# Slot-table build in the token phase: shared tile one-hots on VectorE, weight rows moved from GpSimd to ScalarE

A Trainium2 kernel in raw Bass, reviewed for correctness before it was run.

## The reference

~~~python
import numpy as np
import jax
import jax.numpy as jnp
def _softmax(x, axis=-1):
    return jax.nn.softmax(x, axis=axis)
def _gelu(x):
    return jax.nn.gelu(x, approximate=True)
def _silu(x):
    return jax.nn.silu(x)
def _sigmoid(x):
    return jax.nn.sigmoid(x)
def _layernorm(x, axis=-1, eps=1e-05):
    m = jnp.mean(x, axis=axis, keepdims=True)
    v = jnp.var(x, axis=axis, keepdims=True)
    return (x - m) / jnp.sqrt(v + eps)
def _scatter_add(tgt, idx, src, axis=0):
    return tgt.at[idx].add(src)
def _segment_sum(src, seg, n):
    return jax.ops.segment_sum(src, seg, n)
kernel_name = 'mk_gnn_ffn_d1_gnn_r8_1b2186'
def setup_inputs(seed: int=0):
    np.random.seed(seed)
    _w = jnp.asarray
    def _rec_inputs():
        import jax
        import jax.numpy as jnp
        _gk = jax.random.key(seed)
        x = -0.0002117 + 1 * jax.random.normal(jax.random.fold_in(_gk, 1), (6250, 256), jnp.float32)
        src = jax.random.randint(jax.random.fold_in(_gk, 2), (100000,), 0, 6250, jnp.int32)
        dst = jax.random.randint(jax.random.fold_in(_gk, 3), (100000,), 0, 6250, jnp.int32)
        _o = jnp.argsort(dst, stable=True)
        src = src[_o]
        dst = dst[_o]
        return (x, src, dst)
    x, src, dst = _rec_inputs()
    def _L0_gnn_setup():
        import jax, jax.numpy as jnp
        import numpy as np
        NEG = -1000.0
        SLOPE = 0.01
        N_NODES, N_EDGES, D_IN, D_OUT, N_HEADS = (12500, 200000, 256, 64, 4)
        key = jax.random.key(seed)
        k0, k1, k2, k3, k4 = jax.random.split(key, 5)
        h = jax.random.normal(k0, (N_NODES, D_IN), jnp.float32)
        src = jax.random.randint(k1, (N_EDGES,), 0, N_NODES)
        dst = jax.random.randint(k2, (N_EDGES,), 0, N_NODES)
        W = jax.random.normal(k3, (N_HEADS, D_IN, D_OUT), jnp.float32) / np.sqrt(D_IN)
        att = jax.random.normal(k4, (N_HEADS, 2 * D_OUT), jnp.float32) / np.sqrt(2.0 * D_OUT)
        return {'h': h, 'W': W, 'att': att, 'src': src, 'dst': dst}
    _L0_gnn_all = _L0_gnn_setup()
    _L0_gnn_in = {k: v for k, v in _L0_gnn_all.items() if k in ('W', 'att')}
    del _L0_gnn_all
    def _L0_ffn_setup():
        import jax, jax.numpy as jnp
        import numpy as np
        E = 8
        K = 2
        D = 256
        H = 512
        DOUT = 256
        EPS = 1e-05
        key = jax.random.key(seed)
        ks = jax.random.split(key, 9)
        s = 0.02
        return {'x': jax.random.normal(ks[0], (4, 1024, D), jnp.float32), 'gamma': 1.0 + 0.05 * jax.random.normal(ks[1], (D,), jnp.float32), 'beta': 0.05 * jax.random.normal(ks[2], (D,), jnp.float32), 'Wr': 0.01 * jax.random.normal(ks[3], (D, E), jnp.float32), 'br': jnp.zeros((E,), jnp.float32), 'W1': s * jax.random.normal(ks[4], (E, D, H), jnp.float32), 'b1': s * jax.random.normal(ks[5], (E, H), jnp.float32), 'W2': s * jax.random.normal(ks[6], (E, H, DOUT), jnp.float32), 'b2': s * jax.random.normal(ks[7], (E, DOUT), jnp.float32)}
    _L0_ffn_all = _L0_ffn_setup()
    _L0_ffn_in = {k: v for k, v in _L0_ffn_all.items() if k in ('gamma', 'beta', 'Wr', 'br', 'W1', 'b1', 'W2', 'b2')}
    del _L0_ffn_all
    return {'x': x, 'src': src, 'dst': dst, 'L0_gnn_W': _L0_gnn_in['W'], 'L0_gnn_att': _L0_gnn_in['att'], 'L0_ffn_gamma': _L0_ffn_in['gamma'], 'L0_ffn_beta': _L0_ffn_in['beta'], 'L0_ffn_Wr': _L0_ffn_in['Wr'], 'L0_ffn_br': _L0_ffn_in['br'], 'L0_ffn_W1': _L0_ffn_in['W1'], 'L0_ffn_b1': _L0_ffn_in['b1'], 'L0_ffn_W2': _L0_ffn_in['W2'], 'L0_ffn_b2': _L0_ffn_in['b2']}
def reference(x, src, dst, L0_gnn_W, L0_gnn_att, L0_ffn_gamma, L0_ffn_beta, L0_ffn_Wr, L0_ffn_br, L0_ffn_W1, L0_ffn_b1, L0_ffn_W2, L0_ffn_b2):
    import jax
    import jax.numpy as jnp
    def _L0_gnn_ref(h, W, att, src, dst):
        import jax, jax.numpy as jnp
        import numpy as np
        NEG = -1000.0
        SLOPE = 0.01
        N_NODES, N_EDGES, D_IN, D_OUT, N_HEADS = (12500, 200000, 256, 64, 4)
        N = h.shape[0]
        H, _, F = W.shape
        z = jnp.einsum('nd,hdf->nhf', h, W)
        a_src, a_dst = (att[:, :F], att[:, F:])
        es = jnp.einsum('nhf,hf->nh', z, a_src)
        ed = jnp.einsum('nhf,hf->nh', z, a_dst)
        e = jax.nn.leaky_relu(es[src] + ed[dst], SLOPE)
        e = jnp.where(e == 0.0, NEG, e)
        m = jax.ops.segment_max(e, dst, num_segments=N)
        m = jnp.where(jnp.isfinite(m), m, 0.0)
        ex = jnp.exp(e - m[dst])
        denom = jax.ops.segment_sum(ex, dst, num_segments=N)
        safe = jnp.where(denom[dst] > 0.0, denom[dst], 1.0)
        alpha = ex / safe
        out = jax.ops.segment_sum(alpha[:, :, None] * z[src], dst, num_segments=N)
        return out.reshape(N, H * F)
    def _L0_ffn_ref(x, gamma, beta, Wr, br, W1, b1, W2, b2):
        import jax, jax.numpy as jnp
        import numpy as np
        E = 8
        K = 2
        D = 256
        H = 512
        DOUT = 256
        EPS = 1e-05
        mu = jnp.mean(x, axis=-1, keepdims=True)
        var = jnp.mean(jnp.square(x - mu), axis=-1, keepdims=True)
        xn = (x - mu) * jax.lax.rsqrt(var + EPS) * gamma + beta
        logits = jnp.einsum('bsd,de->bse', xn, Wr) + br
        top_vals, top_idx = jax.lax.top_k(logits, K)
        w = jax.nn.softmax(top_vals, axis=-1)
        w_full = jnp.einsum('bsk,bske->bse', w, jax.nn.one_hot(top_idx, E, dtype=w.dtype))
        y = jnp.zeros(x.shape[:-1] + (DOUT,), x.dtype)
        for e in range(E):
            h = jax.nn.gelu(jnp.einsum('bsd,dh->bsh', xn, W1[e]) + b1[e], approximate=False)
            y_e = jnp.einsum('bsh,hd->bsd', h, W2[e]) + b2[e]
            y = y + y_e * w_full[..., e, None]
        return y
    x = x + _L0_gnn_ref(_layernorm(x, axis=-1), L0_gnn_W, L0_gnn_att, src, dst)
    x = x + _L0_ffn_ref(_layernorm(x, axis=-1)[None], L0_ffn_gamma, L0_ffn_beta, L0_ffn_Wr, L0_ffn_br, L0_ffn_W1, L0_ffn_b1, L0_ffn_W2, L0_ffn_b2)[0]
    return x
_drawn_inputs = setup_inputs
def setup_inputs(seed=0):
    import zlib
    import numpy as np
    out = dict(_drawn_inputs(seed))
    spreads = {'L0_ffn_br': (0.0, 0.1)}
    factors = {'L0_ffn_gamma': 6.339, 'L0_ffn_beta': 5.221, 'L0_ffn_b1': 8.0, 'L0_ffn_b2': 4.402}
    for name, (base, spread) in spreads.items():
        noise = np.random.default_rng([zlib.crc32(name.encode()), seed]).standard_normal(out[name].shape)
        drawn = base * np.exp(spread * noise) if base else spread * noise
        out[name] = jnp.asarray(drawn.astype(out[name].dtype))
    for name, factor in factors.items():
        out[name] = (out[name] * factor).astype(out[name].dtype)
    return out
~~~

## The kernel before

This version passed the check below.

Parts that the change does not touch are left out, as marked.

~~~python
from contextlib import ExitStack
import concourse.bass as bass
from concourse import mybir
P = 128
F32 = mybir.dt.float32
I32 = mybir.dt.int32
ALU = mybir.AluOpType
ACT = mybir.ActivationFunctionType
AX_X = mybir.AxisListType.X
DVE_ONLY = (mybir.EngineType.DVE,)
PE_ONLY = (mybir.EngineType.PE,)
WHY_IN_RANGE = "the table is clamped on the chip to the buffer's range"
N_NODES, N_EDGES = 6250, 100000
D = 256
HEADS, HD = 4, 64
HB = HD + 1
ROW = HEADS * HB + HEADS
E, TOPK, HID = 8, 2, 512
NT = -(-N_NODES // P) + 1
NP = NT * P
PAD_ROW = (NT - 1) * P
ET = -(-N_EDGES // P)
PAD_DST = 8191
SB = 32
NB = -(-(ET + NT - 2) // SB)
NB += NB % 2
STEPS = NB * SB
SJ = -(-(STEPS + 1) // P)
SP = SJ * P
ST_ = (TOPK * N_NODES + E * (P - 1)) // P
XB = 4
ST_ += -ST_ % XB
STX = ST_ + XB
SLOTS = ST_ * P
BIG = 1e30
EPS = 1e-5
SLOPE, NEG = 0.01, -1000.0
class Chain:
    def __init__(self, eng, sem, base=0):
        self.eng, self.sem, self.base, self.n = eng, sem, base, 0
    def __call__(self, ins):
        self.n += 1
        ins.then_inc(self.sem, 1)
        self.eng.wait_ge(self.sem, self.base + self.n)
class Mem:
    def __init__(self, nc, ctx):
        self.nc, self.ctx = nc, ctx
    def sb(self, name, shape, dt=F32):
        return self.ctx.enter_context(self.nc.sbuf_tensor(name, shape, dt))
    def ps(self, name, shape):
        return self.ctx.enter_context(self.nc.psum_tensor(name, shape, F32))
    def sem(self, name):
        return self.ctx.enter_context(self.nc.semaphore(name))
    def sems(self, name, n):
        return [self.sem(f"{name}{i}") for i in range(n)]
def constants_phase(nc, K):
    with ExitStack() as ctx:
        m = Mem(nc, ctx)
        made = m.sem("const_made")
        block = ctx.enter_context(nc.Block())
        @block.gpsimd
        def _(pool):
            link = Chain(pool, made)
            link(nc.gpsimd.memset(K["ident"][:], 0.0))
            link(nc.gpsimd.affine_select(out=K["ident"][:], in_=K["ident"][:], compare_op=ALU.not_equal, fill=1.0,
                                         base=0, pattern=[[-1, P]], channel_multiplier=1))
            link(nc.gpsimd.iota(K["iota_row"][:], pattern=[[1, P]], base=0, channel_multiplier=0,
                                allow_small_or_imprecise_dtypes=True))
            link(nc.gpsimd.iota(K["iota_col"][:], pattern=[[0, 1]], base=0, channel_multiplier=1,
                                allow_small_or_imprecise_dtypes=True))
            link(nc.gpsimd.memset(K["ones"][:], 1.0))
            link(nc.gpsimd.memset(K["eps"][:], EPS))
def step_table_phase(nc, K, dram, src, dst):
    CH = ET // 2
    with ExitStack() as ctx:
        m = Mem(nc, ctx)
        ends = m.sb("tile_ends", [1, 2, ET], I32)
        tiles = m.sb("tile_ends_node_tile", [1, 2, ET])
        row = m.sb("cum_and_shift", [1, 2, ET])
        cb = m.sb("cum_and_shift_all", [P, 2, ET])
        one_row = m.sb("one_row", [1, ET])
        junk = m.sb("junk", [P, ET])
        iota_e = m.sb("iota_e", [P, ET])
        s_col = m.sb("s_col", [P, SJ])
        e_col, d_col, n_col = m.sb("e_col", [P, SJ]), m.sb("d_col", [P, SJ]), m.sb("n_col", [P, SJ])
# ... lines 86 to 99 left out
        turned, copied, rep_in = m.sem("turned"), m.sem("turn_copied"), m.sem("flags_rep_in")
        ctx.enter_context(nc.allow_non_contiguous_dma(reason="one word for an edge tile or a step, once"))
        block = ctx.enter_context(nc.Block())
        e_dram, n_dram, flag_dram = dram["step_edge_tile"], dram["step_node_tile"], dram["flags"]
        @block.sync
        def _(sp):
# ... lines 106 to 112 left out
            for at in (0, SP + 1):
                sp.dma_start(e_dram[at:at + 1].rearrange("(a b) -> a b", b=1), last_tile[:]).then_inc(tbl_out, 16)
            sp.dma_start(n_dram[0:SP].rearrange("(j p) -> p j", p=P), n_int[:]).then_inc(tbl_out, 16)
            sp.wait_ge(tbl_out, 64)
# ... lines 117 to 131 left out
        def _(pool):
            nc.gpsimd.iota(iota_e[:], pattern=[[1, ET]], base=0, channel_multiplier=0,
                           allow_small_or_imprecise_dtypes=True).then_inc(pool_c, 1)
            nc.gpsimd.iota(s_col[:], pattern=[[P, SJ]], base=0, channel_multiplier=1,
                           allow_small_or_imprecise_dtypes=True).then_inc(pool_c, 1)
            nc.gpsimd.memset(last_tile[:], ET - 1).then_inc(pool_c, 1)
            pool.wait_ge(idx_in, 48)
            pool.wait_ge(e_done, 1)
# ... lines 140 to 163 left out
        def _(dve):
# ... lines 165 to 173 left out
            link(v.tensor_tensor(row[0:1, 1, :], row[0:1, 0, :], row[0:1, 1, :], ALU.subtract))
            v.tensor_tensor(row[0:1, 1, :], row[0:1, 1, :], tiles[0:1, 0, :], ALU.subtract).then_inc(row_done, 1)
            dve.wait_ge(bc_done, 1)
            for a in range(2):
# ... lines 178 to 206 left out
def chain_table_phase(nc, K):
    with ExitStack() as ctx:
# ... lines 209 to 214 left out
        def _(pe):
            pe.wait_ge(first_done, 1)
            nc.tensor.matmul(pf[:, 0:NB], K["ones"][0:1, :], first[:], start=True, stop=True).then_inc(f_bc, 1)
        @block.vector
        def _(dve):
# ... lines 220 to 228 left out
def mean_and_rstd(nc, dve, link, stats, mean, rstd, tmp, var_ready, std_ready, n):
# ... lines 230 to 238 left out
    link(v.tensor_tensor(tmp, tmp, half[:, :, 1, 2], ALU.add))
    v.tensor_scalar(rstd, tmp, 1.0 / D, None, ALU.mult).then_inc(var_ready, 1)
    dve.wait_ge(std_ready, n)
    link(v.reciprocal(rstd, rstd))
def node_phase(nc, K, dram, x, W, att):
    ZC = HEADS * HD
    CHUNKS = 5
    TC = NT // CHUNKS
    ZT = TC // 2
    with ExitStack() as ctx:
# ... lines 249 to 285 left out
        def _(pool):
            nc.gpsimd.memset(K["acc"][:], 0.0).then_inc(acc_zero, 1)
            pool.wait_ge(acc_zero, 1)
        @block.tensor
        def _(pe):
            pe.wait_ge(w_s, 16 * (HEADS + 1))
            pe.wait_ge(K["setup"], 1)
            nc.tensor.matmul(a_ps[:], K["ones"][0:1, :], att_in[:], start=True, stop=True).then_inc(att_bc, 1)
            pe.wait_ge(w_ready, 1)
            def turn(t, u):
# ... lines 296 to 316 left out
        def _(act):
            act.wait_ge(var_ready, 1)
            nc.scalar.activation(rstd[:], rstd[:], ACT.Sqrt, bias=K["eps"][:, 0:1]).then_inc(std_ready, 1)
            act.wait_ge(ln_ready, 1)
            def normalise(t, u):
# ... lines 322 to 337 left out
        def _(dve):
# ... lines 339 to 352 left out
            for c in range(CHUNKS):
                dve.wait_ge(x_in[c], 16)
                with dve.Fori(0, 2) as i:
                    for q in range(ZT):
                        t = i * ZT + (c * TC + q)
# ... lines 358 to 363 left out
            def take_rows(i):
                for u in range(2):
                    if not isinstance(i, int):
                        dve.wait_ge(z_out[u], i * 16)
                    for q in range(ZT):
# ... lines 369 to 374 left out
                        v.tensor_copy(K["ed"][:, bass.ds(t, 1), :].rearrange("p a h -> p (a h)"),
                                      z_ps[:, b, ZC + HEADS:ZC + 2 * HEADS]).then_inc(z_free, 1)
                    dve.wait_ge(zch, i * (2 * TC) + (2 * (u + 1) * ZT))
                    dve.sem_inc(z_copied, 1)
            take_rows(0)
            with dve.Fori(1, CHUNKS) as i:
                take_rows(i)
            dve.wait_ge(z_free, NT + 2)
def lasting(nc, ctx):
    m = Mem(nc, ctx)
    return {
        "ident": m.sb("ident", [P, P]), "iota_row": m.sb("iota_row", [P, P]), "iota_col": m.sb("iota_col", [P, 1]),
        "ones": m.sb("ones", [P, P]), "eps": m.sb("eps", [P, 1]), "setup": m.sem("setup"),
        "acc": m.sb("acc", [P, NT, HEADS * HB]),
    }
def graph_tables(nc, ctx):
    m = Mem(nc, ctx)
    return {
        "step_node": m.sb("step_node", [1, 1 + STEPS + SB], I32),
        "loc_dst": m.sb("loc_dst", [P, SP]),
        "src_idx": m.sb("src_idx", [P, SP], I32),
        "reset_fwd": m.sb("reset_fwd", [P, NB, P]),
        "reset_bwd": m.sb("reset_bwd", [P, NB, P]),
        "whole": m.sb("whole", [P, 2, NB]),
        "goes_on": m.sb("goes_on", [1, NB]), "first_node": m.sb("first_node", [P, NB]),
        "ed": m.sb("ed", [P, NT, HEADS]),
    }
def expert_buffers(nc, ctx):
    m = Mem(nc, ctx)
    return {
        "w1": m.sb("w1_all", [P, 2, E * HID]), "w2": m.sb("w2_all", [P, 4, E * D]),
        "b1": m.sb("b1_all", [P, E * HID]), "b2": m.sb("b2_all", [P, E * D]), "weights_in": m.sem("weights_in"),
        "tile_expert": m.sb("tile_expert", [1, STX], I32),
        "slot_token": m.sb("slot_token", [P, STX], I32), "slot_weight": m.sb("slot_weight", [P, STX]),
    }
def edge_phase(nc, K, dram):
    G4 = SB // 4
    S8 = SB // 8
    HK = HEADS * (SB + 1)
    YG = 4
    Y = 2 * YG
    GROUPS = SB // YG
    with ExitStack() as ctx:
# ... lines 418 to 451 left out
        BUILD = {0: (1, 3), 4: (2, 0), 6: (2, 1), 7: (2, 2)}
        SCORES, MAXIMA, CHAINS, ENTER, FIRST = 2, 3, 4, 5, 7
        TURN = {0: (1, "D2 D3 T4 T5"), 1: (1, "D4 T6 D5 T7"), 2: (1, "D6 D7"),
                5: (2, "T0 T1"), 6: (2, "D0 D1"), 7: (2, "T2 T3")}
        T_SCORES, T_ENDS, T_ENTER, T_WEIGHTS = 3, 4, 5, 6
# ... lines 457 to 460 left out
        def _(pool):
            Q = SB // 4
# ... lines 463 to 588 left out
        def _(dve):
            v = nc.vector
            PER = 14
            def reset(o, b):
                return K[("reset_fwd", "reset_bwd")[o]][:, bass.ds(b, 1), :].rearrange("p a i -> p (a i)")
            def build_onehots(b, u, g):
                loc = K["loc_dst"][:, bass.ds(b * SB + g * 8, 8)]
                v.tensor_tensor(onehot[:, u, g * 8:(g + 1) * 8, :],
                                loc.unsqueeze(2).broadcast_to([P, 8, P]),
                                K["iota_row"][:].unsqueeze(1).broadcast_to([P, 8, P]),
                                ALU.is_equal).then_inc(oh_built, 1)
            def scores(b, u, link, gathered):
                link(v.tensor_copy(whole_now[:], K["whole"][:, :, bass.ds(b, 1)].rearrange("p o b -> p (o b)")))
# ... lines 602 to 635 left out
            def exponents(b, link):
# ... lines 637 to 643 left out
                dve.wait_ge(g_done, b + 1)
                v.tensor_scalar(g4[:], g4[:], 1.0, None, ALU.subtract).then_inc(gm_ready, 1)
                link(v.tensor_tensor(top, fwd[:], bwd[:], ALU.max))
                v.tensor_tensor(top, e_ps[:, 0:P], top, ALU.subtract).then_inc(x_ready, 1)
            def first_scale(b, link):
                dve.wait_ge(gm_bc, b + 1)
                link(v.tensor_scalar(node_scale[:], small[:, 0:HEADS], K["first_node"][:, bass.ds(b, 1)], 1.0,
                                     ALU.mult, ALU.add))
            def move_last(b, u, node, linked):
# ... lines 653 to 655 left out
                dve.wait_ge(dmain, linked)
            def load_nodes(at, n):
                return nc.values_load_multi_w_load_instructions(
                    K["step_node"][0:1, bass.ds(at, n)], engines=DVE_ONLY, min_val=0, max_val=NT - 1,
                    skip_runtime_bounds_check_because=WHY_IN_RANGE)[1]
            def weigh(b, u, g):
                dve.wait_ge(mm_done, b * SB + (g + 1) * YG)
                ks = slice(g * YG, (g + 1) * YG)
                v.tensor_tensor(y[:, g % 2].rearrange("p s (h f) -> p s h f", h=HEADS),
                                rows[:, u, ks, 0:HEADS * HB].rearrange("p s (h f) -> p s h f", h=HEADS),
                                wt[:, u, :, ks].rearrange("p h s -> p s h").unsqueeze(3)
                                .broadcast_to([P, YG, HEADS, HB]), ALU.mult).then_inc(y_ready, 1)
                if g % 2 and g > 2:
                    dve.sem_inc(rows_free, 1)
            def move_changed(b, u, nodes, at, first, last):
                for j in range(first, last):
                    with dve.If(nodes[j - at] == nodes[j + 1 - at]):
                        dve.sem_inc(sums_ok, 1)
                    with dve.Else():
# ... lines 675 to 679 left out
                        dve.drain().then_inc(sums_ok, 1)
            def settle(b, u, g, nodes, at):
                first, last = g * YG - 1, (g + 1) * YG - 1
                with dve.If(nodes[first - at] == nodes[last - at]):
# ... lines 684 to 740 left out
            for g in range(3):
                build_onehots(1, 1, g)
            with dve.Fori(0, NB // 2 - 1) as i:
                for u in range(2):
                    steps(i * 2 + u, u, 2, i * (16 * SB) + 16 * SB * (u + 1))
            steps(NB - 2, 0, 1, 16 * SB * (NB // 2))
            steps(NB - 1, 1, 0, None)
            move_last(NB, 1, load_nodes(NB * SB, 1)[0], NB * 2 + 1)
def token_phase(nc, K, M, dram, x, gamma, beta, Wr, br, W1, b1, W2, b2, out):
    CHUNKS = 10
    TC = NT // CHUNKS
    NR = NT * E
    KT = TOPK * NT
    acc = K["acc"]
    with ExitStack() as ctx:
        m = Mem(nc, ctx)
        xin = m.sb("x_chunk", [P, 2, TC, D])
        stats, mean, rstd, tmp = (m.sb("stats2", [P, NT, 6]), m.sb("mean2", [P, NT]), m.sb("rstd2", [P, NT]),
                                  m.sb("ln_tmp2", [P, NT]))
        den, den2 = m.sb("den", [P, NT, HEADS]), m.sb("den2", [P, NT, HEADS])
        att, shift = m.sb("att_out", [P, 2, TC, D]), m.sb("ln_shift", [P, NT])
        gam, bet, br_b = m.sb("gamma_b", [P, D]), m.sb("beta_b", [P, D]), m.sb("br_b", [P, E])
        wr = m.sb("wr", [P, 2, E])
        xT = m.sb("xT2", [P, 2, TC, 2 * P])
        lg, lg2 = m.sb("logits", [P, NT, E]), m.sb("logits2", [P, NT, E])
        iota_e, valid = m.sb("iota_expert", [P, E]), m.sb("valid", [P, NT])
        tok_f = m.sb("token_f", [P, NT])
        best, which = m.sb("best", [P, TOPK, NT]), m.sb("which", [P, TOPK, NT])
        oh, cand = m.sb("expert_oh", [P, TOPK, NT, E]), m.sb("cand", [P, NT, E])
        tot, inc, keep = m.sb("tot", [P, E, KT]), m.sb("inc", [P, E, KT]), m.sb("keep", [P, E, KT])
        jt, gt = m.sb("jt", [P, ST_]), m.sb("gt", [P, E, ST_])
        ntl, ctl, base = m.sb("ntiles", [P, E]), m.sb("cum_tiles", [P, E]), m.sb("slot_base", [P, E])
        rank = m.sb("rank", [P, TOPK, NT, E])
        pos, pos_i = m.sb("pos", [P, TOPK, NT]), m.sb("pos_i", [P, TOPK, NT], I32)
        wgt = m.sb("wgt", [P, TOPK, NT])
        hi, lo, w_of = m.sb("slot_hi", [P, NT, TOPK]), m.sb("slot_lo", [P, NT, TOPK]), m.sb("w_of", [P, NT, TOPK])
        id1, pad1, free = m.sb("token_plus_1", [P, NT]), m.sb("pad_plus_1", [P, 1]), m.sb("free_slot", [P, STX])
        before = m.sb("before", [P, P])
        exp_f = att[0:1].rearrange("a u t d -> a (u t d)")[:, 0:STX * E].rearrange("a (t e) -> a t e", e=E)
        jrow = m.sb("tile_row", [P, STX])
        exp_s = m.sb("tile_expert_s", [1, STX])
        QC = TC * TOPK
        place = [att[:, u].rearrange("p t (a n) -> p (t a) n", n=P) for u in range(2)]
        in_tile = [flat[:, 0:QC * 2 * STX].rearrange("p (q s) -> p q s", q=QC)
                   for flat in (xin[:].rearrange("p u t d -> p (u t d)"), xT[:].rearrange("p u t n -> p (u t n)"))]
        t_ps, l_ps, r_ps = m.ps("t2_ps", [P, 2, 512]), m.ps("l_ps", [P, 2, 512]), m.ps("r_ps", [P, 4, 512])
        small_in, w_in, x_in, x_used = m.sem("small_in"), M["weights_in"], m.sems("x2_in", 2), m.sem("x_used")
        dch, x1_done, x1_out, made = m.sem("dve_t"), m.sem("x1_done"), m.sem("x1_out"), m.sem("made")
        st_done, var_ready, std_ready, ach = m.sem("st_done"), m.sem("var2"), m.sem("std2"), m.sem("att_ch")
        xn_out, xt_done, xt_cp = m.sems("xn2_out", 2), m.sem("xt2_done"), m.sem("xt2_cp")
        l_done, l_free, ex_in, ex_out = m.sem("l_done"), m.sem("l_free"), m.sem("ex_in"), m.sem("ex_out")
        oh_done, r_done, slots_known = m.sem("oh_done"), m.sem("r_done"), m.sem("slots_known")
        ids_built, w_built, sel_used = m.sem("ids_built"), m.sem("w_built"), m.sem("sel_used")
        ln_ready, ln1_done, ln2_done = m.sem("ln_ready"), m.sem("ln1_done"), m.sem("ln2_done")
        gb, norm_c = m.sem("gb"), m.sem("norm_c")
        block = ctx.enter_context(nc.Block())
        TWOS = -(-TC // 2)
        def tile(t):
            return acc[:, bass.ds(t, 1), 0:D].rearrange("p a f -> p (a f)")
        def twos(m):
            return range(2 * m, min(2 * m + 2, TC))
        @block.sync
        def _(sp):
            for u in range(2):
                sp.dma_start(xin[:, u], x[u * TC * P:(u + 1) * TC * P, :].rearrange("(t p) d -> p t d", p=P)
                             ).then_inc(x_in[u], 16)
            for o, a in ((gam, gamma), (bet, beta), (br_b, br)):
                sp.dma_start(o[:], a.rearrange("(o d) -> o d", o=1).broadcast_to([P, a.shape[0]])
                             ).then_inc(small_in, 16)
            sp.dma_start(wr[:], Wr.rearrange("(k p) e -> p k e", p=P)).then_inc(small_in, 16)
# ... lines 811 to 818 left out
            for c in range(CHUNKS - 2, CHUNKS):
                sp.wait_ge(x_used, c + 1)
                store_x1(c)
            with sp.Fori(0, CHUNKS // 2) as i:
                for u in range(2):
                    sp.wait_ge(norm_c, i * 2 + (u + 1))
                    sp.dma_start(dram["xn"][bass.ds((i * 2 + u) * (TC * P), TC * P), :]
                                 .rearrange("(t p) d -> p t d", p=P), xin[:, u]).then_inc(xn_out[u], 16)
            for u in range(2):
                sp.wait_ge(xn_out[u], 16 * (CHUNKS // 2))
            sp.wait_ge(x1_out, 16 * CHUNKS)
        @block.gpsimd
        def _(pool):
            g = nc.gpsimd
            link = Chain(pool, gb)
            kw = dict(allow_small_or_imprecise_dtypes=True)
            link(g.iota(iota_e[:], pattern=[[1, E]], base=0, channel_multiplier=0, **kw))
            link(g.iota(tok_f[:], pattern=[[P, NT]], base=0, channel_multiplier=1, **kw))
            link(g.iota(jt[:], pattern=[[P, ST_]], base=0, channel_multiplier=0, **kw))
            link(g.iota(jrow[:], pattern=[[1, STX]], base=0, channel_multiplier=0, **kw))
            link(g.memset(keep[:], 1.0))
            link(g.memset(keep[:, :, 0:1], 0.0))
            link(g.affine_select(out=before[:], in_=K["ones"][:], compare_op=ALU.is_gt, fill=0.0, base=0,
                                 pattern=[[1, P]], channel_multiplier=-1))
            pool.sem_inc(made, 1)
            pool.wait_ge(slots_known, 1)
            def weights_in_tile(i):
                for u in range(2):
                    if not isinstance(i, int):
                        pool.wait_ge(sel_used, i * 2 + (u - 1))
                    for t in range(TC):
                        for k in range(TOPK):
                            at = i * (2 * TC) + (u * TC + t)
                            ins = g.tensor_scalar(in_tile[u][:, t * TOPK + k, STX:2 * STX], jrow[:],
                                                  hi[:, bass.ds(at, 1), k], w_of[:, bass.ds(at, 1), k],
                                                  ALU.is_equal, ALU.mult)
                    ins.then_inc(w_built, 1)
            weights_in_tile(0)
            with pool.Fori(1, CHUNKS // 2) as i:
                weights_in_tile(i)
        @block.tensor
        def _(pe):
            pe.wait_ge(small_in, 64)
            with pe.Fori(0, CHUNKS // 2) as i:
                for u in range(2):
                    c = i * 2 + u
                    pe.wait_ge(norm_c, c + 1)
                    for n in range(TWOS):
                        pe.wait_ge(xt_cp, c * TWOS + (n + 1))
                        for q, t in enumerate(twos(n)):
                            for k in range(2):
                                mm = nc.tensor.transpose(
# ... lines 871 to 879 left out
                    mm.then_inc(l_done, 1)
            pe.wait_ge(oh_done, 1)
            pe.wait_ge(made, 1)
            for k in range(TOPK):
                rhs = oh[:, k].rearrange("p t e -> p (t e)")
                nc.tensor.matmul(r_ps[:, k, 0:NR], before[:], rhs, start=True, stop=True)
                mm = nc.tensor.matmul(r_ps[:, 2 + k, 0:NR], K["ones"][:], rhs, start=True, stop=True)
            mm.then_inc(r_done, 1)
            def slot_tables(i, start):
                for u in range(2):
                    pe.wait_ge(ids_built, i * 2 + (u + 1))
                    pe.wait_ge(w_built, i * 2 + (u + 1))
                    for q in range(QC):
                        mm = nc.tensor.matmul(l_ps[:, 0, 0:2 * STX], place[u][:, q, :], in_tile[u][:, q, :],
                                              start=(start and u == 0 and q == 0), stop=True, skip_group_check=True)
                    mm.then_inc(sel_used, 1)
            slot_tables(0, True)
            with pe.Fori(1, CHUNKS // 2) as i:
                slot_tables(i, False)
        @block.scalar
        def _(act):
            act.sem_inc(xt_cp, 2)
            for n in range(2):
                act.wait_ge(var_ready, n + 1)
                nc.scalar.activation(rstd[:], rstd[:], ACT.Sqrt, bias=K["eps"][:, 0:1]).then_inc(std_ready, 1)
                act.wait_ge(ln_ready, n + 1)
                if n == 0:
# ... lines 907 to 910 left out
                    for k in range(4):
                        act.dma_start(M["w2"][:, k].rearrange("p (e h) -> p e h", e=E),
                                      W2[:, k * P:(k + 1) * P, :].rearrange("e p h -> p e h")).then_inc(w_in, 16)
                    act.dma_start(M["b1"][:], b1.rearrange("(o e) h -> o (e h)", o=1).broadcast_to([P, E * HID])
                                  ).then_inc(w_in, 16)
                    act.dma_start(M["b2"][:], b2.rearrange("(o e) h -> o (e h)", o=1).broadcast_to([P, E * D])
                                  ).then_inc(w_in, 16)
                    with act.Fori(0, CHUNKS) as c:
                        for q in range(TC):
                            t = c * TC + q
                            nc.scalar.activation(tile(t), tile(t), ACT.Identity, bias=shift[:, bass.ds(t, 1)],
                                                 scale=rstd[:, bass.ds(t, 1)]).then_inc(ln1_done, 1)
            def normalise(c, u):
                act.wait_ge(ach, c + (CHUNKS - 1))
                for q in range(TC):
                    t = c * TC + q
                    nc.scalar.activation(att[:, u, q], tile(t), ACT.Identity, bias=shift[:, bass.ds(t, 1)],
                                         scale=rstd[:, bass.ds(t, 1)]).then_inc(ln2_done, 1)
            def copy_turned(c, u):
                act.wait_ge(l_free, c + 1)
# ... lines 931 to 934 left out
                                   t_ps[:, (u * TWOS + n) % 2, 0:len(ts) * 2 * P]).then_inc(xt_cp, 1)
            normalise(0, 0)
            normalise(1, 1)
            copy_turned(0, 0)
            with act.Fori(1, CHUNKS // 2) as i:
                normalise(i * 2, 0)
                copy_turned(i * 2 - 1, 1)
                normalise(i * 2 + 1, 1)
                copy_turned(i * 2, 0)
            copy_turned(CHUNKS - 1, 1)
            act.wait_ge(ex_in, 1)
            nc.scalar.activation(wgt[:, 1, :], wgt[:, 1, :], ACT.Exp).then_inc(ex_out, 1)
            act.wait_ge(w_in, 16 * 8)
        @block.vector
        def _(dve):
            v = nc.vector
            link = Chain(dve, dch)
            dve.sem_inc(l_free, 2)
            d_in = acc[:].rearrange("p t (h f) -> p t h f", h=HEADS)[:, :, :, HD]
            link(v.tensor_scalar(den2[:], d_in, 0.0, None, ALU.is_le))
            link(v.tensor_tensor(den[:], d_in, den2[:], ALU.add))
            link(v.reciprocal(den[:], den[:]))
            def stats_of(t):
                v.bn_stats(stats[:, bass.ds(t, 1), :].rearrange("p a c -> p (a c)"), tile(t)).then_inc(st_done, 1)
            def rows_of(c):
                return acc[:, bass.ds(c * TC, TC)]
            def layer_norm(n):
                dve.wait_ge(st_done, n * NT)
                mean_and_rstd(nc, dve, link, stats[:], mean[:], rstd[:], tmp[:], var_ready, std_ready, n)
                v.scalar_tensor_tensor(out=shift[:], in0=mean[:], scalar=-1.0, in1=rstd[:], op0=ALU.mult, op1=ALU.mult
                                       ).then_inc(ln_ready, 1)
            with dve.Fori(0, CHUNKS // 2) as i:
                for u in range(2):
                    c = i * 2 + u
                    v.tensor_tensor(att[:, u].rearrange("p t (h f) -> p (t h) f", h=HEADS),
                                    rows_of(c).rearrange("p t (h f) -> p (t h) f", h=HEADS)[:, :, 0:HD],
                                    den[:, bass.ds(c * TC, TC), :].rearrange("p t h -> p (t h)").unsqueeze(2)
                                    .broadcast_to([P, TC * HEADS, HD]), ALU.mult).then_inc(ach, 1)
                    dve.wait_ge(ach, c + 1)
                    dve.wait_ge(x_in[u], i * 16 + 16)
# ... lines 975 to 978 left out
            layer_norm(1)
            with dve.Fori(0, CHUNKS) as c:
                for q in range(TC):
                    dve.wait_ge(ln1_done, c * TC + (q + 1))
# ... lines 983 to 995 left out
            def take_logits(c, u):
                dve.wait_ge(l_done, c + 1)
                v.tensor_tensor(lg[:, bass.ds(c * TC, TC), :], l_ps[:, u, 0:TC * E].rearrange("p (t e) -> p t e", e=E),
                                br_b[:].unsqueeze(1).broadcast_to([P, TC, E]), ALU.add).then_inc(l_free, 1)
            scale_and_shift(0, 0)
            scale_and_shift(1, 1)
# ... lines 1002 to 1008 left out
            dve.wait_ge(made, 1)
            ie = iota_e[:].unsqueeze(1).broadcast_to([P, NT, E])
            link(v.tensor_scalar(valid[:], tok_f[:], float(N_NODES), None, ALU.is_lt))
            for k in range(TOPK):
                src_l = (lg, lg2)[k]
                bk, wk = best[:, k].unsqueeze(2), which[:, k].unsqueeze(2)
                link(v.tensor_reduce(best[:, k], src_l[:], AX_X, ALU.max))
                link(v.tensor_tensor(cand[:], src_l[:], bk.broadcast_to([P, NT, E]), ALU.is_equal))
                link(v.tensor_scalar(cand[:], cand[:], 1.0, -float(E), ALU.subtract, ALU.mult))
                link(v.tensor_tensor(cand[:], cand[:], ie, ALU.add))
                link(v.tensor_reduce(which[:, k], cand[:], AX_X, ALU.min))
                link(v.tensor_tensor(oh[:, k], ie, wk.broadcast_to([P, NT, E]), ALU.is_equal))
                if k == 0:
                    link(v.tensor_scalar(cand[:], oh[:, 0], -BIG, None, ALU.mult))
                    link(v.tensor_tensor(lg2[:], lg[:], cand[:], ALU.add))
                link(v.tensor_tensor(oh[:, k], oh[:, k], valid[:].unsqueeze(2).broadcast_to([P, NT, E]), ALU.mult))
            dve.sem_inc(oh_done, 1)
            v.tensor_tensor(wgt[:, 1, :], best[:, 1, :], best[:, 0, :], ALU.subtract).then_inc(ex_in, 1)
            dve.wait_ge(ex_out, 1)
            link(v.tensor_scalar(wgt[:, 0, :], wgt[:, 1, :], 1.0, None, ALU.add))
            link(v.reciprocal(wgt[:, 0, :], wgt[:, 0, :]))
            link(v.tensor_tensor(wgt[:, 1, :], wgt[:, 1, :], wgt[:, 0, :], ALU.mult))
            dve.wait_ge(r_done, 1)
            for k in range(TOPK):
                link(v.tensor_copy(tot[:, :, k * NT:(k + 1) * NT],
                                   r_ps[:, 2 + k, 0:NR].rearrange("p (t e) -> p e t", e=E)))
            fl = "p e s -> p (e s)"
            link(v.tensor_tensor_scan(inc[:].rearrange(fl), keep[:].rearrange(fl), tot[:].rearrange(fl), 0.0,
                                      ALU.mult, ALU.add))
            link(v.tensor_tensor(gt[:], inc[:, :, KT - 1:KT].broadcast_to([P, E, ST_]),
                                 jt[:].unsqueeze(1).broadcast_to([P, E, ST_]), ALU.is_gt))
            link(v.tensor_reduce(ntl[:], gt[:], AX_X, ALU.add))
            link(v.tensor_tensor_scan(ctl[:], K["ones"][:, 0:E], ntl[:], 0.0, ALU.mult, ALU.add))
            link(v.tensor_tensor(base[:], ctl[:], ntl[:], ALU.subtract))
            link(v.tensor_scalar(base[:], base[:], float(P), None, ALU.mult))
            link(v.tensor_tensor(inc[:], inc[:], tot[:], ALU.subtract))
            link(v.tensor_tensor(inc[:], inc[:], base[:].unsqueeze(2).broadcast_to([P, E, KT]), ALU.add))
            for k in range(TOPK):
                link(v.tensor_tensor(rank[:, k], r_ps[:, k, 0:NR].rearrange("p (t e) -> p t e", e=E),
                                     inc[:, :, k * NT:(k + 1) * NT].rearrange("p e t -> p t e"), ALU.add))
            link(v.tensor_tensor(rank[:], rank[:], oh[:], ALU.mult))
            link(v.tensor_reduce(pos[:], rank[:], AX_X, ALU.add))
            link(v.tensor_tensor(exp_f, ctl[0:1].unsqueeze(1).broadcast_to([1, STX, E]),
                                 jrow[0:1].unsqueeze(2).broadcast_to([1, STX, E]), ALU.is_le))
            link(v.tensor_reduce(exp_s[:], exp_f, AX_X, ALU.add))
            link(v.tensor_scalar(M["tile_expert"][:], exp_s[:], float(E - 1), None, ALU.min))
            link(v.tensor_scalar(tmp[:], valid[:], 0.0, float(STX * P), ALU.is_equal, ALU.mult))
            link(v.tensor_tensor(pos[:], pos[:], tmp[:].unsqueeze(1).broadcast_to([P, TOPK, NT]), ALU.add))
            link(v.tensor_copy(pos_i[:], pos[:]))
            link(v.tensor_scalar(pos_i[:], pos_i[:], 7, None, ALU.arith_shift_right))
            link(v.tensor_copy(hi[:].rearrange("p t k -> p k t"), pos_i[:]))
            link(v.scalar_tensor_tensor(out=lo[:].rearrange("p t k -> p k t"), in0=hi[:].rearrange("p t k -> p k t"),
                                        scalar=-float(P), in1=pos[:], op0=ALU.mult, op1=ALU.add))
            link(v.tensor_copy(w_of[:].rearrange("p t k -> p k t"), wgt[:]))
            link(v.tensor_scalar(id1[:], tok_f[:], 1.0, None, ALU.add))
            link(v.tensor_scalar(pad1[:], K["iota_col"][:, 0:1], float(PAD_ROW + 1), None, ALU.add))
            for u in range(2):
                dve.wait_ge(xn_out[u], 16 * (CHUNKS // 2))
            dve.sem_inc(slots_known, 1)
            def tokens_in_tile(i):
                for u in range(2):
                    if not isinstance(i, int):
                        dve.wait_ge(sel_used, i * 2 + (u - 1))
                    at = i * (2 * TC) + u * TC
                    v.tensor_tensor(place[u], lo[:, bass.ds(at, TC), :].rearrange("p t k -> p (t k)").unsqueeze(2)
                                    .broadcast_to([P, QC, P]),
                                    K["iota_row"][:].unsqueeze(1).broadcast_to([P, QC, P]), ALU.is_equal)
                    for t in range(TC):
                        for k in range(TOPK):
                            ins = v.tensor_scalar(in_tile[u][:, t * TOPK + k, 0:STX], jrow[:],
                                                  hi[:, bass.ds(at + t, 1), k], id1[:, bass.ds(at + t, 1)],
                                                  ALU.is_equal, ALU.mult)
                    ins.then_inc(ids_built, 1)
            tokens_in_tile(0)
            with dve.Fori(1, CHUNKS // 2) as i:
                tokens_in_tile(i)
            dve.wait_ge(sel_used, CHUNKS)
            link(v.tensor_scalar(free[:], l_ps[:, 0, 0:STX], 0.0, pad1[:, 0:1], ALU.is_equal, ALU.mult))
            link(v.scalar_tensor_tensor(out=free[:], in0=l_ps[:, 0, 0:STX], scalar=-1.0, in1=free[:], op0=ALU.add,
                                        op1=ALU.add))
            link(v.tensor_copy(M["slot_token"][:], free[:]))
            link(v.tensor_copy(M["slot_weight"][:], l_ps[:, 0, STX:2 * STX]))
def expert_phase(nc, K, M, dram, out):
    tok, wgt = M["slot_token"], M["slot_weight"]
    with ExitStack() as ctx:
# ... lines 1094 to 1106 left out
        block = ctx.enter_context(nc.Block())
        @block.gpsimd
        def _(pool):
            g = nc.gpsimd
            def gather(t, u, n):
                g.tensor_copy(g_idx[:, u:u + 1], tok[:, bass.ds(t, 1)]).then_inc(ic, 1)
# ... lines 1113 to 1191 left out
        def _(dve):
# ... lines 1193 to 1211 left out
            with dve.Fori(0, ST_ // XB) as i:
                ex = experts(i * XB, XB + 1)
                for u in range(XB):
# ... lines 1215 to 1224 left out
                    dve.wait_ge(y_ps_free, t + 3)
                    v.tensor_scalar(ysb[:, u], ysb[:, u], wgt[:, bass.ds(t, 1)], None, ALU.mult).then_inc(ysb_done, 1)
def build(nc, x, src, dst, W, att, gamma, beta, Wr, br, W1, b1, W2, b2, out):
    def scratch(name, shape, dt):
        return nc.dram_tensor(name, shape, dt, kind="Internal").ap()
# ... lines 1230 to 1234 left out
    with ExitStack() as ctx:
        K = lasting(nc, ctx)
# ... lines 1237 to 1243 left out
        M = expert_buffers(nc, ctx)
        token_phase(nc, K, M, dram, x, gamma, beta, Wr, br, W1, b1, W2, b2, out)
        expert_phase(nc, K, M, dram, out)
def kernel(x, src, dst, L0_gnn_W, L0_gnn_att, L0_ffn_gamma, L0_ffn_beta, L0_ffn_Wr, L0_ffn_br, L0_ffn_W1,
# ... lines 1248 to 1264 left out
    args = [nc.dram_tensor(name, a.shape, mybir.dt.from_np(a.dtype), kind="ExternalInput").ap()
            for name, a in arrays.items()]
    out = nc.dram_tensor("out", (NP, D), F32, kind="ExternalOutput").ap()
# ... lines 1268 to 1271 left out
~~~

## The change

The slot tables need, for each token pick, a row that is one-hot over slot tiles, scaled once by the token id and once by the routing weight. The old code built each row separately, with VectorE making the id half and GpSimd the weight half. The new code has VectorE build the one-hots of ten picks in one wide compare and scale them by the ids in one wide multiply. ScalarE scales the same one-hots by the weights with `ACT.Identity` and a per-partition scale, and the one-hots reuse the memory of `inc` and `keep`, whose work is finished by then.

~~~diff
--- before.py
+++ after.py
@@ -69,8 +69,9 @@
             link(nc.gpsimd.iota(K["iota_col"][:], pattern=[[0, 1]], base=0, channel_multiplier=1,
                                 allow_small_or_imprecise_dtypes=True))
             link(nc.gpsimd.memset(K["ones"][:], 1.0))
             link(nc.gpsimd.memset(K["eps"][:], EPS))
+            link(nc.gpsimd.memset(K["zero"][:], 0.0))
 def step_table_phase(nc, K, dram, src, dst):
     CH = ET // 2
     with ExitStack() as ctx:
         m = Mem(nc, ctx)
@@ -383,9 +384,9 @@
 def lasting(nc, ctx):
     m = Mem(nc, ctx)
     return {
         "ident": m.sb("ident", [P, P]), "iota_row": m.sb("iota_row", [P, P]), "iota_col": m.sb("iota_col", [P, 1]),
-        "ones": m.sb("ones", [P, P]), "eps": m.sb("eps", [P, 1]), "setup": m.sem("setup"),
+        "ones": m.sb("ones", [P, P]), "eps": m.sb("eps", [P, 1]), "zero": m.sb("zero", [P, 1]), "setup": m.sem("setup"),
         "acc": m.sb("acc", [P, NT, HEADS * HB]),
     }
 def graph_tables(nc, ctx):
     m = Mem(nc, ctx)
@@ -766,21 +767,23 @@
         iota_e, valid = m.sb("iota_expert", [P, E]), m.sb("valid", [P, NT])
         tok_f = m.sb("token_f", [P, NT])
         best, which = m.sb("best", [P, TOPK, NT]), m.sb("which", [P, TOPK, NT])
         oh, cand = m.sb("expert_oh", [P, TOPK, NT, E]), m.sb("cand", [P, NT, E])
-        tot, inc, keep = m.sb("tot", [P, E, KT]), m.sb("inc", [P, E, KT]), m.sb("keep", [P, E, KT])
+        tot, running = m.sb("tot", [P, E, KT]), m.sb("running", [P, 2, E, KT])
+        inc, keep = running[:, 0], running[:, 1]
         jt, gt = m.sb("jt", [P, ST_]), m.sb("gt", [P, E, ST_])
         ntl, ctl, base = m.sb("ntiles", [P, E]), m.sb("cum_tiles", [P, E]), m.sb("slot_base", [P, E])
         rank = m.sb("rank", [P, TOPK, NT, E])
         pos, pos_i = m.sb("pos", [P, TOPK, NT]), m.sb("pos_i", [P, TOPK, NT], I32)
         wgt = m.sb("wgt", [P, TOPK, NT])
         hi, lo, w_of = m.sb("slot_hi", [P, NT, TOPK]), m.sb("slot_lo", [P, NT, TOPK]), m.sb("w_of", [P, NT, TOPK])
-        id1, pad1, free = m.sb("token_plus_1", [P, NT]), m.sb("pad_plus_1", [P, 1]), m.sb("free_slot", [P, STX])
+        id1, pad1, free = m.sb("token_plus_1", [P, NT, TOPK]), m.sb("pad_plus_1", [P, 1]), m.sb("free_slot", [P, STX])
         before = m.sb("before", [P, P])
         exp_f = att[0:1].rearrange("a u t d -> a (u t d)")[:, 0:STX * E].rearrange("a (t e) -> a t e", e=E)
         jrow = m.sb("tile_row", [P, STX])
         exp_s = m.sb("tile_expert_s", [1, STX])
         QC = TC * TOPK
+        tile_is = running[:].rearrange("p a e s -> p (a e s)")[:, 0:QC * STX].rearrange("p (q s) -> p q s", q=QC)
         place = [att[:, u].rearrange("p t (a n) -> p (t a) n", n=P) for u in range(2)]
         in_tile = [flat[:, 0:QC * 2 * STX].rearrange("p (q s) -> p q s", q=QC)
                    for flat in (xin[:].rearrange("p u t d -> p (u t d)"), xT[:].rearrange("p u t n -> p (u t n)"))]
         t_ps, l_ps, r_ps = m.ps("t2_ps", [P, 2, 512]), m.ps("l_ps", [P, 2, 512]), m.ps("r_ps", [P, 4, 512])
@@ -788,9 +791,9 @@
         dch, x1_done, x1_out, made = m.sem("dve_t"), m.sem("x1_done"), m.sem("x1_out"), m.sem("made")
         st_done, var_ready, std_ready, ach = m.sem("st_done"), m.sem("var2"), m.sem("std2"), m.sem("att_ch")
         xn_out, xt_done, xt_cp = m.sems("xn2_out", 2), m.sem("xt2_done"), m.sem("xt2_cp")
         l_done, l_free, ex_in, ex_out = m.sem("l_done"), m.sem("l_free"), m.sem("ex_in"), m.sem("ex_out")
-        oh_done, r_done, slots_known = m.sem("oh_done"), m.sem("r_done"), m.sem("slots_known")
+        oh_done, r_done, tile_oh = m.sem("oh_done"), m.sem("r_done"), m.sem("tile_one_hots")
         ids_built, w_built, sel_used = m.sem("ids_built"), m.sem("w_built"), m.sem("sel_used")
         ln_ready, ln1_done, ln2_done = m.sem("ln_ready"), m.sem("ln1_done"), m.sem("ln2_done")
         gb, norm_c = m.sem("gb"), m.sem("norm_c")
         block = ctx.enter_context(nc.Block())
@@ -835,28 +838,13 @@
             link(g.iota(iota_e[:], pattern=[[1, E]], base=0, channel_multiplier=0, **kw))
             link(g.iota(tok_f[:], pattern=[[P, NT]], base=0, channel_multiplier=1, **kw))
             link(g.iota(jt[:], pattern=[[P, ST_]], base=0, channel_multiplier=0, **kw))
             link(g.iota(jrow[:], pattern=[[1, STX]], base=0, channel_multiplier=0, **kw))
-            link(g.memset(keep[:], 1.0))
+            link(g.memset(keep, 1.0))
             link(g.memset(keep[:, :, 0:1], 0.0))
             link(g.affine_select(out=before[:], in_=K["ones"][:], compare_op=ALU.is_gt, fill=0.0, base=0,
                                  pattern=[[1, P]], channel_multiplier=-1))
             pool.sem_inc(made, 1)
-            pool.wait_ge(slots_known, 1)
-            def weights_in_tile(i):
-                for u in range(2):
-                    if not isinstance(i, int):
-                        pool.wait_ge(sel_used, i * 2 + (u - 1))
-                    for t in range(TC):
-                        for k in range(TOPK):
-                            at = i * (2 * TC) + (u * TC + t)
-                            ins = g.tensor_scalar(in_tile[u][:, t * TOPK + k, STX:2 * STX], jrow[:],
-                                                  hi[:, bass.ds(at, 1), k], w_of[:, bass.ds(at, 1), k],
-                                                  ALU.is_equal, ALU.mult)
-                    ins.then_inc(w_built, 1)
-            weights_in_tile(0)
-            with pool.Fori(1, CHUNKS // 2) as i:
-                weights_in_tile(i)
         @block.tensor
         def _(pe):
             pe.wait_ge(small_in, 64)
             with pe.Fori(0, CHUNKS // 2) as i:
@@ -943,8 +931,23 @@
                 copy_turned(i * 2, 0)
             copy_turned(CHUNKS - 1, 1)
             act.wait_ge(ex_in, 1)
             nc.scalar.activation(wgt[:, 1, :], wgt[:, 1, :], ACT.Exp).then_inc(ex_out, 1)
+            def weights_in_tile(i):
+                for u in range(2):
+                    act.wait_ge(tile_oh, i * 2 + (u + 1))
+                    if not isinstance(i, int):
+                        act.wait_ge(sel_used, i * 2 + (u - 1))
+                    for t in range(TC):
+                        for k in range(TOPK):
+                            at = i * (2 * TC) + (u * TC + t)
+                            ins = nc.scalar.activation(in_tile[u][:, t * TOPK + k, STX:2 * STX],
+                                                       tile_is[:, t * TOPK + k, :], ACT.Identity,
+                                                       bias=K["zero"][:, 0:1], scale=w_of[:, bass.ds(at, 1), k])
+                    ins.then_inc(w_built, 1)
+            weights_in_tile(0)
+            with act.Fori(1, CHUNKS // 2) as i:
+                weights_in_tile(i)
             act.wait_ge(w_in, 16 * 8)
         @block.vector
         def _(dve):
             v = nc.vector
@@ -1032,18 +1035,18 @@
             for k in range(TOPK):
                 link(v.tensor_copy(tot[:, :, k * NT:(k + 1) * NT],
                                    r_ps[:, 2 + k, 0:NR].rearrange("p (t e) -> p e t", e=E)))
             fl = "p e s -> p (e s)"
-            link(v.tensor_tensor_scan(inc[:].rearrange(fl), keep[:].rearrange(fl), tot[:].rearrange(fl), 0.0,
+            link(v.tensor_tensor_scan(inc.rearrange(fl), keep.rearrange(fl), tot[:].rearrange(fl), 0.0,
                                       ALU.mult, ALU.add))
             link(v.tensor_tensor(gt[:], inc[:, :, KT - 1:KT].broadcast_to([P, E, ST_]),
                                  jt[:].unsqueeze(1).broadcast_to([P, E, ST_]), ALU.is_gt))
             link(v.tensor_reduce(ntl[:], gt[:], AX_X, ALU.add))
             link(v.tensor_tensor_scan(ctl[:], K["ones"][:, 0:E], ntl[:], 0.0, ALU.mult, ALU.add))
             link(v.tensor_tensor(base[:], ctl[:], ntl[:], ALU.subtract))
             link(v.tensor_scalar(base[:], base[:], float(P), None, ALU.mult))
-            link(v.tensor_tensor(inc[:], inc[:], tot[:], ALU.subtract))
-            link(v.tensor_tensor(inc[:], inc[:], base[:].unsqueeze(2).broadcast_to([P, E, KT]), ALU.add))
+            link(v.tensor_tensor(inc, inc, tot[:], ALU.subtract))
+            link(v.tensor_tensor(inc, inc, base[:].unsqueeze(2).broadcast_to([P, E, KT]), ALU.add))
             for k in range(TOPK):
                 link(v.tensor_tensor(rank[:, k], r_ps[:, k, 0:NR].rearrange("p (t e) -> p t e", e=E),
                                      inc[:, :, k * NT:(k + 1) * NT].rearrange("p e t -> p t e"), ALU.add))
             link(v.tensor_tensor(rank[:], rank[:], oh[:], ALU.mult))
@@ -1059,27 +1062,31 @@
             link(v.tensor_copy(hi[:].rearrange("p t k -> p k t"), pos_i[:]))
             link(v.scalar_tensor_tensor(out=lo[:].rearrange("p t k -> p k t"), in0=hi[:].rearrange("p t k -> p k t"),
                                         scalar=-float(P), in1=pos[:], op0=ALU.mult, op1=ALU.add))
             link(v.tensor_copy(w_of[:].rearrange("p t k -> p k t"), wgt[:]))
-            link(v.tensor_scalar(id1[:], tok_f[:], 1.0, None, ALU.add))
+            link(v.tensor_scalar(id1[:], tok_f[:].unsqueeze(2).broadcast_to([P, NT, TOPK]), 1.0, None, ALU.add))
             link(v.tensor_scalar(pad1[:], K["iota_col"][:, 0:1], float(PAD_ROW + 1), None, ALU.add))
             for u in range(2):
                 dve.wait_ge(xn_out[u], 16 * (CHUNKS // 2))
-            dve.sem_inc(slots_known, 1)
             def tokens_in_tile(i):
                 for u in range(2):
                     if not isinstance(i, int):
                         dve.wait_ge(sel_used, i * 2 + (u - 1))
                     at = i * (2 * TC) + u * TC
-                    v.tensor_tensor(place[u], lo[:, bass.ds(at, TC), :].rearrange("p t k -> p (t k)").unsqueeze(2)
-                                    .broadcast_to([P, QC, P]),
+                    def each(a, width):
+                        return a.unsqueeze(2).broadcast_to([P, QC, width])
+                    v.tensor_tensor(place[u], each(lo[:, bass.ds(at, TC), :].rearrange("p t k -> p (t k)"), P),
                                     K["iota_row"][:].unsqueeze(1).broadcast_to([P, QC, P]), ALU.is_equal)
-                    for t in range(TC):
-                        for k in range(TOPK):
-                            ins = v.tensor_scalar(in_tile[u][:, t * TOPK + k, 0:STX], jrow[:],
-                                                  hi[:, bass.ds(at + t, 1), k], id1[:, bass.ds(at + t, 1)],
-                                                  ALU.is_equal, ALU.mult)
-                    ins.then_inc(ids_built, 1)
+                    if u or not isinstance(i, int):
+                        dve.wait_ge(ids_built, i * 2 + u)
+                        dve.wait_ge(w_built, i * 2 + u)
+                    v.tensor_tensor(tile_is, each(hi[:, bass.ds(at, TC), :].rearrange("p t k -> p (t k)"), STX),
+                                    jrow[:].unsqueeze(1).broadcast_to([P, QC, STX]), ALU.is_equal
+                                    ).then_inc(tile_oh, 1)
+                    dve.wait_ge(tile_oh, i * 2 + (u + 1))
+                    v.tensor_tensor(in_tile[u][:, :, 0:STX], tile_is,
+                                    each(id1[:, bass.ds(at, TC), :].rearrange("p t k -> p (t k)"), STX), ALU.mult
+                                    ).then_inc(ids_built, 1)
             tokens_in_tile(0)
             with dve.Fori(1, CHUNKS // 2) as i:
                 tokens_in_tile(i)
             dve.wait_ge(sel_used, CHUNKS)
~~~

## The check

The check is the build for the chip, then a run in the instruction-level simulator with its race detector on. The run must end, and the outputs must be finite and agree with the reference within bounds. The ways it can end:

A. it passes
B. a data race: two accesses to the same memory (SBUF, PSUM or DRAM) that nothing orders, a PSUM bank conflict among them
C. a semaphore race: a wait that different increments can meet, or an increment or clear that is not ordered with a wait and can change what the wait sees
D. deadlock or hang: instructions wait on each other for ever, whether the build finds the cycle, the simulator stops, or the run times out
E. NaN or inf turns up in an output or on the way
F. wrong values: finite, but they differ from the reference by more than the check allows
G. a read of memory that was never written or still holds another tile's data, or an access out of bounds
H. the build refuses the kernel: no space, an operand or instruction that the hardware rules do not allow, or a check of the builder such as low-precision accumulation
I. the chip stops the program with an error

## The review, before the run

Sizes: `TC` = 5, `QC` = 10, `NT` = 50, `KT` = 100, `ST_` = 108, `STX` = 112. The loops run i = 0 (plain Python) and then `Fori(1, 5)`, which gives ten (i, u) rounds.

**`tile_is`, one buffer with two readers (least trusted).** VectorE writes it, VectorE reads it for the ids and ScalarE reads it for the weights.
- Write to read on VectorE: `dve.wait_ge(tile_oh, i * 2 + (u + 1))` follows the compare. The Trainium skill's "VectorE: DVE Perf Modes" says the pipeline drain alone does not make such a read safe, so this wait is needed, and it is there.
- Write to read on ScalarE: `act.wait_ge(tile_oh, i * 2 + (u + 1))`.
- Reuse: `dve.wait_ge(ids_built, i * 2 + u)` and `dve.wait_ge(w_built, i * 2 + u)`. Each semaphore rises once per round, so before round 2i+u the count is exactly 2i+u when both earlier readers are done. The skipped case (0, 0) has no earlier reader.
- Only the last of ten activations raises `w_built`. ScalarE runs in order, and the old GpSimd and VectorE loops signalled in the same way.

**Aliasing with `running`.** `tile_is` takes 1120 of 1600 words: all of `inc` and 320 words of `keep`. The last read of `inc` is the linked `rank` add, and `keep` is last read by the linked scan. GpSimd's memsets of `keep` precede `made`, for which VectorE waits.

**`in_tile[u]`.** VectorE writes columns 0:112, ScalarE writes 112:224, and TensorE reads both after `ids_built` and `w_built` reach 2i+u+1. Reuse waits for `sel_used` ≥ 2i+u-1, which is the count after round (i-1, u). Both writers hold that wait.

**First use of `xin` and `xT` by ScalarE.** `slots_known` is gone. The first `tile_oh` increment comes after VectorE's waits for both `xn_out` semaphores, so the stores from `xin` are finished. It also comes after `take_logits` waited for `l_done`, so TensorE has finished with `xT`. `w_of` and the final `wgt` are linked writes before it.

**Deadlock.** VectorE round r needs ScalarE round r-1 and TensorE round r-2. ScalarE round r needs the compare of round r and TensorE round r-2. TensorE round r needs both writers of round r. There is no cycle. The final `sel_used` is 10, matching `dve.wait_ge(sel_used, CHUNKS)`.

**Semaphores.** `tile_oh`, `w_built`, `ids_built` and `sel_used` each have one incrementing engine. VectorE cannot raise `tile_oh` past a round before ScalarE finishes it. The semaphore count is unchanged.

**Shapes.** `running[:, 0]` and `running[:, 1]` are [P, 8, 100] access patterns, and the later uses drop `[:]` consistently. `id1` is now [P, 50, 2], so its slice flattens to ten picks in the (t, k) order of `lo` and `hi`. The scale `w_of[:, bass.ds(at, 1), k]` is [P, 1]; `rstd[:, bass.ds(t, 1)]` is a precedent for a register-held scale.

**Initialisation.** `K["zero"]` is set in the constants phase, on the same chain as `eps`. Every column of `in_tile` is written before TensorE reads it.

**Numerics.** ScalarE computes 1·w + 0 or 0·w + 0, the product that GpSimd formed. The Trainium skill's "ScalarE: Activation LUTs" lists identity among the one-ULP functions and says cheap functions such as identity are in every table set. Padding picks have `hi` ≥ 112 and match nothing, as before.

**Space.** Lasting buffers take 53,548 bytes, expert buffers 91,456 and the token phase 67,140, for 212,144 in all. Rounding each buffer up to 32 bytes gives about 212,576. The Trainium skill's "SBUF — State Buffer" leaves about 208 KiB, or 212,992 bytes. The change adds 204 bytes, about 224 rounded, so it fits, but narrowly. The edge phase gains only the four-byte `zero` (32 rounded). Its buffers are partly left out, so that is the one suspicion not closed by a visible line.

Chances: A 86%, B 3%, C 1%, D 2%, E 1%, F 1%, G 1%, H 5%, I 0%.
Forecast: A

## The result

The version passed the check.

## An earlier try

An earlier version of this change failed with a data race:

~~~text
RaceCondition: Single-core race (core 0)
WRITE(running) without proper synchronization with prior op READ(running) which is DVE instruction #1596, but this WRITE is only synchronized with DVE instructions through #1595.
Prior Instruction I-8139 : DVE TensorTensor wait:S[tile_one_hots]>=1 out=[dt.float32@x_chunk_set:[[2560, 128], [224, 10], [1, 112]]] in=[dt.float32@running_set:[[1600, 128], [1, 1120]], dt.float32@token_plus_1_set:[[100, 128], [1, 10], [0, 112]]] op=AluOpType.mult  update:S[ids_built]++1
Current Instruction I-8142 : DVE TensorTensor wait:S[w_built]>=1 out=[dt.float32@running_set:[[1600, 128], [1, 1120]]] in=[dt.float32@slot_hi_set+10:[[100, 128], [1, 10], [0, 112]], dt.float32@tile_row_set:[[112, 128], [0, 10], [1, 112]]] op=AluOpType.is_equal  update:S[tile_one_hots]++1
~~~

From that version to this one:

~~~diff
--- before.py
+++ after.py
@@ -1071,18 +1071,19 @@
                 for u in range(2):
                     if not isinstance(i, int):
                         dve.wait_ge(sel_used, i * 2 + (u - 1))
                     at = i * (2 * TC) + u * TC
                     def each(a, width):
                         return a.unsqueeze(2).broadcast_to([P, QC, width])
                     v.tensor_tensor(place[u], each(lo[:, bass.ds(at, TC), :].rearrange("p t k -> p (t k)"), P),
                                     K["iota_row"][:].unsqueeze(1).broadcast_to([P, QC, P]), ALU.is_equal)
                     if u or not isinstance(i, int):
+                        dve.wait_ge(ids_built, i * 2 + u)
                         dve.wait_ge(w_built, i * 2 + u)
                     v.tensor_tensor(tile_is, each(hi[:, bass.ds(at, TC), :].rearrange("p t k -> p (t k)"), STX),
                                     jrow[:].unsqueeze(1).broadcast_to([P, QC, STX]), ALU.is_equal
                                     ).then_inc(tile_oh, 1)
                     dve.wait_ge(tile_oh, i * 2 + (u + 1))
                     v.tensor_tensor(in_tile[u][:, :, 0:STX], tile_is,
                                     each(id1[:, bass.ds(at, TC), :].rearrange("p t k -> p (t k)"), STX), ALU.mult
                                     ).then_inc(ids_built, 1)
             tokens_in_tile(0)
~~~

## Why

The run passed, and an earlier try that lacked one line did not, so the place that decides the change is known: `tile_is`.

**One buffer, two readers.** VectorE fills `tile_is` with a compare, VectorE reads it in the id multiply, and ScalarE reads it in ten activations. Number the ten rounds r = 2i + u. Before the compare of round r stand two waits:

- `dve.wait_ge(w_built, i * 2 + u)` holds until ScalarE has finished round r-1.
- `dve.wait_ge(ids_built, i * 2 + u)` holds until VectorE's own multiply of round r-1 has finished.

Each semaphore rises once per round, so a count of r means that rounds 0 to r-1 are done. Round 0 has no earlier reader and skips both.

**What the earlier try shows.** It had only the `w_built` wait. The refused write carries `wait:S[w_built]>=1` and reads `slot_hi_set+10`. With `at` = 5 and two picks per tile, that is the compare of i = 0, u = 1. The earlier read carries `wait:S[tile_one_hots]>=1` and updates `ids_built`, so it is the multiply of i = 0, u = 0.

The message says the write was ordered with VectorE only through #1595, while the read was #1596. That fits the code. VectorE had waited for its compare through `tile_oh`, and ScalarE's `w_built` also rests on that compare. Nothing waited for the multiply that came next. The other engine's completion says nothing of VectorE's own read. The difference between the two versions is the single `ids_built` wait.

**Why the `sel_used` wait does not cover it.** From round 2 on, round r waits for `sel_used` ≥ r-1, so TensorE has finished round r-2; rounds 0 and 1, the refused write's round among them, have no such wait. That leaves the readers of round r-1 open. By the same count the `w_built` wait is needed for ScalarE; a version without it was not run.

**Write to read.** `dve.wait_ge(tile_oh, i * 2 + (u + 1))` orders the compare before the multiply on VectorE, and ScalarE has the same count in `act.wait_ge(tile_oh, i * 2 + (u + 1))`. Leaving out either was not run.

**Old contents of the memory.** `tile_is` lies over `inc` and part of `keep`. The last reads of both are linked VectorE instructions, and GpSimd's memsets come before `made`, for which VectorE waits.

**The removed `slots_known`.** It told GpSimd that `w_of`, `xin` and `xT` were ready. The first `tile_oh` increment now tells ScalarE so, because it comes after VectorE's linked copy into `w_of`, its waits on `xn_out` and its waits on `l_done`.

**Operand tables.** TensorE waits for `ids_built` and `w_built` of a round before it reads both halves of `in_tile[u]`, and both writers wait for `sel_used` before they reuse it.

**Values.** The activation forms one-hot times weight plus `K["zero"]`, and `zero` is filled in the constants phase. A padding pick has position 112 * 128, so its `hi` is 112 and it matches none of `jrow`'s 0 to 111.

The evidence does not show how much room was left in SBUF, only that the build accepted it, nor how near the outputs came to the bounds.

## On a chip

The earlier try shows that the race detector objects to an unwaited write after a read on one engine; whether a chip would have given wrong data there is not shown, since the Trainium skill's "VectorE: DVE Perf Modes" reports measured stale data for reads after writes. That ScalarE's `Identity` passes the weights exactly on a chip is not shown either: the one-ULP figure in "ScalarE: Activation LUTs" is a generation budget that does not by itself promise exactness, and no chip run is shown.

## The review in hindsight

The forecast was right. The deciding step was the reuse bullet, which put the `ids_built` and `w_built` waits side by side and counted 2i+u for both readers, VectorE's own included. The earlier try failed for want of exactly the first of those waits.

Two real gaps remain. The review cites the same-engine rule only for the write to read through `tile_oh`; it lists the `ids_built` wait without saying that a write after VectorE's own read needs one too, though that is the less obvious case. It also never discusses `place[u]`, whose compare raises no semaphore of its own and is signalled to TensorE through later increments on the same engine: `ids_built`, and `tile_oh` by way of ScalarE's `w_built`.

The doubt over space in the edge phase concerned lines left out; the build accepted the kernel.

## What to carry to other kernels

When a buffer rewritten each round has readers on two engines, list for each reader a wait or an explicit drain before the rewrite that shows its read completed, directly or through what another engine had itself waited for, and count the writer's own engine as a reader. A wait on the other engine's semaphore orders the write with that engine's signalled work and with what that engine had itself waited for, which may stop one instruction short of the local read. When work moves to another engine and an old ready signal is dropped, find the new signal and check that it comes after everything the old one stood for.
